# A change to a kernel

A Trainium2 kernel in raw Bass. Each change is traced through the code before it is run; then its result is given, and at the end why.

## The inputs

From the reference program:

~~~python
kernel_name = 'mk_gps_d1_gnn_r8_33d41a'
~~~

The reference program's inputs, by name, type and shape:

~~~text
x: float32 [6250, 256]
src: int32 [100000]
dst: int32 [100000]
L0_gnn_W: float32 [256, 256]
L0_mix_wq: float32 [256, 256]
L0_mix_bq: float32 [256]
L0_mix_wk: float32 [256, 256]
L0_mix_bk: float32 [256]
L0_mix_wv: float32 [256, 256]
L0_mix_bv: float32 [256]
L0_mix_wo: float32 [256, 256]
L0_mix_bo: float32 [256]
L0_ffn_Wr: float32 [256, 8]
L0_ffn_br: float32 [8]
L0_ffn_ln_g: float32 [8, 256]
L0_ffn_ln_b: float32 [8, 256]
L0_ffn_W1: float32 [8, 256, 1024]
L0_ffn_b1: float32 [8, 1024]
L0_ffn_W2: float32 [8, 1024, 256]
L0_ffn_b2: float32 [8, 256]
~~~

## The kernel

This version passes the check below. Parts that the changes do not touch are left out, as marked.

~~~python
import concourse.bass as bass
from concourse import mybir
from contextlib import ExitStack
F32, BF16, I32, I16 = mybir.dt.float32, mybir.dt.bfloat16, mybir.dt.int32, mybir.dt.int16
ALU = mybir.AluOpType
ACT = mybir.ActivationFunctionType
AX = mybir.AxisListType
P = 128
N_NODES = 6250
D = 256
KD = D // P
NT = -(-N_NODES // P)
# ... lines 13 to 15 left out
LN_EPS = 1e-5
# ... lines 17 to 32 left out
UNROLL = 4
BATCHES = 4
ROWS_MAX = (N_EDGES + (ROW - 1) * NT * P) // ROW
CHUNKS_MAX = (ROWS_MAX + (RPC - 1) * NT) // RPC
STEPS = -(-CHUNKS_MAX // (BATCHES * UNROLL))
CHUNKS = STEPS * BATCHES * UNROLL
CG = 8
CPAD = CG * P
E = 8
TOPK = 2
H = 1024
# ... lines 44 to 49 stand in the diff
CT_DVE = 28
# ... lines 51 to 56 stand in the diff
    def __init__(self, eng, sem):
        self.eng, self.sem, self.count = eng, sem, 0
    def add(self, ins):
        self.count += 1
        return ins.then_inc(self.sem, 1)
    def sync(self):
        self.eng.wait_ge(self.sem, self.count)
    def link(self, ins):
        self.add(ins)
        self.sync()
def when(eng, tick, sem, value):
    if not isinstance(value, int):
        eng.wait_ge(sem, value)
        eng.sem_inc(tick, 1)
    elif value > 0:
        eng.wait_ge(sem, value)
def tiles(eng, body, slots=2):
    for t in range(slots):
        body(t, t)
    with eng.Fori(1, NT // slots) as i:
        for s in range(slots):
            body(i * slots + s, s)
    for t in range(NT // slots * slots, NT):
        body(t, t % slots)
def gps_layer(nc, x, src, dst, src_rest, dst_rest, gnn_w, wq, bq, wkv, bkv, wo, bo,
              wr, br, ln_gT, ln_bT, w1, b1, w2, b2, out):
    ctx = ExitStack()
    with ctx:
        def sb(name, words, dt=F32):
            return ctx.enter_context(nc.sbuf_tensor(name, [P, words], dt))
        def sem(name):
            return ctx.enter_context(nc.semaphore(name))
# ... lines 89 to 93 left out
        token_x = dram("token_x", [NT * P, D], F32)
        slot_y = dram("slot_y", [SLOTS, D], F32)
        bias_rows = dram("bias_rows", [E, 3, D], BF16)
# ... lines 97 to 99 left out
        ACC = sb("ACC", (NT + 1) * D)
        CONST = sb("CONST", 4 * P)
        SMALL = sb("SMALL", 27 * 50)
        BIG = sb("BIG", 5650)
        S1, S2 = KD * NT * P, NT * D
        def piece(area, at, n, dt=F32):
            words = n if dt in (F32, I32) else (n + 1) // 2
            ap = area[:, at:at + words]
            return ap if dt == F32 else ap.bitcast(dt)
        def grid(area, at, a, b, dt=F32):
            return piece(area, at, a * b, dt).rearrange("p (a b) -> p a b", b=b)
        ident, iota, tri, ones = (CONST[:, k * P:(k + 1) * P] for k in range(4))
        acc = grid(ACC, 0, NT + 1, D)
        def small(k, n=NT, dt=F32):
            return piece(SMALL, 50 * k, n, dt)
        rstd, nmr, mask, dinv, junk = (small(k) for k in range(5))
        gate0, gate1 = small(5), small(6)
        place0, place1 = small(7, NT, I32), small(8, NT, I32)
        bqc, pcol = small(9, KD), piece(SMALL, 452, 1)
        g_s, b_s = grid(SMALL, 454, KD, E), grid(SMALL, 470, KD, E)
        col = [small(k, 50) for k in range(10, 24)]
        rstd2a, rstd2, nmr2 = (small(k) for k in range(24, 27))
# ... lines 122 to 152 left out
        NH = P // DEPTH
# ... lines 154 to 163 left out
        OH = [grid(area, at + UNROLL * P * s, UNROLL, P) for area, at in ((BIG, 4098), (W2A, S2 + 2 * CHUNKS)) for s in range(2)]
        tile_row = W2A[0:1, S2 + 2976:S2 + 2976 + CPAD // 2].bitcast(I16)
        idx_s = [piece(W2A, S2 + 3784 + UNROLL * s, UNROLL, I32) for s in range(BATCHES)]
        NE = NT * E
        logits, pick0, pick1, both = (grid(BIG, NE * k, NT, E) for k in range(4))
        tmp, rank, totals, runs = (grid(BIG, NE * k, NT, E) for k in range(4, 8))
        x2 = [piece(BIG, 3136 + 256 * s, D) for s in range(4)]
        x2T = [grid(BIG, NE * 4 + 256 * s, KD, P) for s in range(4)]
        wr_s, br_s = grid(BIG, 5448, KD, E), piece(BIG, 5464, E)
        stats2 = grid(BIG, 5150, NT, 6)
        expert_m8 = grid(BIG, 4192, NT, E)
        exp_tot, exp_tiles, exp_base, slot_e, exp_i = (piece(BIG, 4592 + 16 * k, E) for k in range(5))
        expI = piece(BIG, 4680, E, I32)
        xs2 = [piece(BIG, NE + 256 * s, D) for s in range(4)]
# ... lines 178 to 182 left out
        slot_at, slot_tile, token_tile = (piece(BIG, 5100 + 50 * k, PICKS, BF16) for k in range(3))
        row_1 = piece(BIG, 5250, 1)
        zero_row = BIG[0:1, 5260:5260 + ST].bitcast(BF16)
# ... lines 186 to 191 stand in the diff
        w1_s = W1A[:, :].rearrange("p (e k n) -> p e k n", e=E, k=KD)
        x_in = [piece(area, at + 256 * s, D) for area, at in ((BIG, 0), (SMALL, 820)) for s in range(2)]
        x_inT = [grid(BIG, 512 + 256 * s, KD, P) for s in range(2)]
        w1_now = grid(BIG, 1024, KD, H)
        hidT = [grid(BIG, 3072 + H * s, KH, P) for s in range(2)]
# ... lines 197 to 204 left out
        B = [ctx.enter_context(nc.psum_tensor(f"B{k}", [P, 512], F32)) for k in range(8)]
        tk_v, tk_a, tk_t, tk_g, tk_s = (sem(n) for n in ("tk_v", "tk_a", "tk_t", "tk_g", "tk_s"))
# ... lines 207 to 215 left out
        bn_done, pairs_ready = sem("bn_done"), sem("pairs_ready")
        oh_ready, oh_free = sem("oh_ready"), sem("oh_free")
        std_in, std_out = sem("std_in"), sem("std_out")
# ... lines 219 to 226 left out
        q_terms, q_ps, q_mixed, q_mixedT_ps, q_mixedT, q_out, q_added = (
            sem("q_terms"), sem("q_ps"), sem("q_mixed"), sem("q_mixedT_ps"), sem("q_mixedT"), sem("q_out"), sem("q_added"))
        raw_in, unpacked, unp_T, unp_out = sem("raw_in"), sem("unpacked"), sem("unp_T"), sem("unp_out")
# ... lines 230 to 242 stand in the diff
        xs_ready, xs_out = sem("xs_ready"), [sem(f"xs_out{s}") for s in range(4)]
        pc_ready, pc_used, tokens_ps, slots_ready, zero_ready = sem("pc_ready"), sem("pc_used"), sem("tokens_ps"), sem("slots_ready"), sem("zero_ready")
        ones3_ready = sem("ones3_ready")
# ... lines 246 to 254 left out
        def _(sp):
# ... lines 256 to 275 left out
            for k in range(TPARTS):
                sp.wait_ge(table_ready, k + 1)
                ts_ = slice(k * TPART, (k + 1) * TPART)
                sp.dma_start(table.rearrange("(t p) d -> p t d", p=P)[:, ts_, :], acc[:, ts_, :]).then_inc(table_out, 16)
            sp.dma_start(wo_s, wo.rearrange("(k p) n -> p k n", p=P)).then_inc(wo_in, 16)
            for s in range(2):
                sp.wait_ge(scat[s], 16 * GR * ((NG + 1 - s) // 2))
            sp.wait_ge(kv_done, NT)
            sp.wait_ge(ctile_out, 16)
# ... lines 285 to 310 stand in the diff
            sp.wait_ge(slot_e_out, 16)
            sp.dma_start(expert_row, slot_experts.rearrange("(o p) -> o p", o=1)).then_inc(slot_e_in, 16)
            sp.wait_ge(slot_e_in, 16)
            def expert_of(t):
                return nc.sync.value_load(expert_row[0:1, bass.ds(t, 1)], min_val=0, max_val=E - 1)
            def load_y_bias(t, s):
                e = expert_of(t)
                when(sp, tk_s, y_ps, t - 1)
                sp.dma_start(y_bias[s], bias_rows[bass.ds(e, 1), :, :].rearrange("o s n -> (o s) n")).then_inc(y_bias_in[s], 16)
            def send_y(t, s):
                when(sp, tk_s, y_ready, t + 1)
# ... lines 322 to 324 left out
            with sp.Fori(0, (ST - 3) // 2) as i:
# ... lines 326 to 341 left out
        def _(pool):
# ... lines 343 to 345 left out
            pool.sem_inc(consts_ready, 1)
# ... lines 347 to 361 left out
            pool.sem_inc(consts_ready, 1)
# ... lines 363 to 368 left out
            with pool.Fori(0, NG // 2) as i:
# ... lines 370 to 373 left out
            def gather_batch(n, h):
                when(pool, tk_g, idx_ready, n + 1)
                for u in range(UNROLL):
                    if u % 2 == 0:
                        when(pool, tk_g, seg, (n - BATCHES) * UNROLL + u + 2)
                    pool.indirect_dma_start(G[h][:, u, :], None, table,
                                            bass.IndirectOffsetOnAxis(ap=idx_s[h][:, u:u + 1], axis=0)).then_inc(gath[h], 16)
            for h in range(BATCHES):
                gather_batch(h, h)
            with pool.Fori(1, STEPS) as i:
# ... lines 384 to 390 stand in the diff
                                        bass.IndirectOffsetOnAxis(ap=x_idx[s], axis=0)).then_inc(xs_in[s], 16)
            with pool.Fori(0, ST // 4) as i:
                for s in range(4):
# ... lines 394 to 402 left out
            tiles(pool, combine, 4)
        @block.vector
        def _(dve):
            ch = Chain(dve, dve_steps)
            def tt(o, a, b, op):
                return dve.tensor_tensor(o, a, b, op)
            def ts(o, a, s1, op0, s2=None, op1=ALU.bypass):
                return dve.tensor_scalar(o, a, s1, s2, op0, op1)
# ... lines 411 to 416 left out
            dve.sem_inc(pads_set, 1)
# ... lines 418 to 427 left out
            dve.sem_inc(tile_of_ready, 1)
# ... lines 429 to 435 left out
            with dve.Fori(0, CT_DVE // 7) as i:
                for u in range(7):
# ... lines 438 to 440 left out
                    if u != 0:
                        dve.drain()
# ... lines 443 to 452 left out
            dve.sem_inc(counts_ready, 1)
# ... lines 454 to 480 left out
            dve.sem_inc(ctile_ready, 1)
            dve.wait_ge(ctile_T, 1)
            ch.link(dve.tensor_copy(CT_row, B[6][0:CG, 128:256]))
            dve.sem_inc(ctile_row, 1)
            def half_stats(st6):
                mean, var, dm = col[9], col[10], col[11]
                ch.add(tt(mean[:, 0:NT], st6[:, :, 1], st6[:, :, 4], ALU.add))
                ch.add(tt(dm[:, 0:NT], st6[:, :, 1], st6[:, :, 4], ALU.subtract))
                ch.add(tt(var[:, 0:NT], st6[:, :, 2], st6[:, :, 5], ALU.add))
                ch.sync()
                ch.add(ts(mean[:, 0:NT], mean[:, 0:NT], 0.5, ALU.mult))
                ch.add(tt(dm[:, 0:NT], dm[:, 0:NT], dm[:, 0:NT], ALU.mult))
                ch.add(ts(var[:, 0:NT], var[:, 0:NT], 1.0 / D, ALU.mult))
                ch.sync()
                ch.link(dve.scalar_tensor_tensor(out=var[:, 0:NT], in0=dm[:, 0:NT], scalar=0.25, in1=var[:, 0:NT],
                                                 op0=ALU.mult, op1=ALU.add))
                return mean, var
# ... lines 498 to 505 left out
            def sort_group(g, s, first, hist):
                for u in range(GSTEPS):
                    eight = sorted_g[:, 8 * u:8 * u + 8]
                    dve.max(eight, work)
                    dve.drain()
# ... lines 511 to 513 left out
                    dve.drain()
                when(dve, tk_v, scat[s], (g - s) * (8 * GR))
                ts(stage_raw[s], sorted_i, MASK, ALU.bitwise_xor, MASK, ALU.bitwise_and)
                dve.drain()
                ts(row_tileI, stage_raw[s][:, ::ROW], CODE + 7, ALU.logical_shift_right)
                dve.drain()
                dve.tensor_copy(row_tile, row_tileI)
                dve.drain()
                tt(lookup, row_tile.unsqueeze(2).to_broadcast([P, GR, NT + 1]),
                   iota[:, 0:NT + 1].unsqueeze(1).to_broadcast([P, GR, NT + 1]), ALU.is_equal)
                dve.drain()
                tt(lookup, lookup, off.unsqueeze(1).to_broadcast([P, GR, NT + 1]), ALU.mult)
                dve.drain()
                dve.tensor_reduce(row_sum, lookup, axis=AX.X, op=ALU.add)
                dve.drain()
                tt(row_at[s], row_sum, row_k, ALU.add).then_inc(stage_ready, 1)
                dve.drain()
                ts(row_k, row_k, float(GR), ALU.add)
                dve.drain()
# ... lines 533 to 535 left out
            def stats_of(first, n, per):
                with dve.Fori(0, n // per) as i:
                    for u in range(per):
                        t = i * per + (first + u)
                        dve.bn_stats(stats_x[:, bass.ds(t, 1), :], xr[:, bass.ds(t, 1), :]).then_inc(bn_done, 1)
# ... lines 541 to 543 left out
            dve.wait_ge(bn_done, NT)
            mean, var = half_stats(stats_x)
            ch.link(ts(var[:, 0:NT], var[:, 0:NT], LN_EPS, ALU.add))
            dve.sem_inc(std_in, 1)
            dve.wait_ge(std_out, 1)
            ch.link(dve.reciprocal(rstd, col[12][:, 0:NT]))
            ch.link(dve.scalar_tensor_tensor(out=nmr, in0=mean[:, 0:NT], scalar=-1.0, in1=rstd, op0=ALU.mult, op1=ALU.mult))
            dve.sem_inc(norm_ready, 1)
# ... lines 552 to 559 left out
            dve.sem_inc(std_in, 1)
            dve.wait_ge(std_out, 2)
# ... lines 562 to 578 left out
            dve.sem_inc(kvbd_ready, 1)
            def divide(t):
# ... lines 581 to 585 left out
                dve.drain()
                dve.reciprocal(q_den, q_den)
                dve.drain()
                tt(mixed.rearrange("p (g h d) -> p g h d", g=KD, h=NH), res[:, :, 0:P].rearrange("p g (h d) -> p g h d", h=NH),
                   den.unsqueeze(3).to_broadcast([P, KD, NH, DEPTH]), ALU.mult).then_inc(q_mixed, 1)
            def add_attention(t):
                when(dve, tk_v, q_out, t + 1)
                xt = xr[:, bass.ds(t, 1), :].rearrange("p o d -> p (o d)")
                tt(xt, xt, B[7][:, 0:D], ALU.add).then_inc(q_added, 1)
# ... lines 595 to 602 left out
            dve.sem_inc(unpacked, 1)
# ... lines 604 to 609 left out
            dve.sem_inc(unp_out, 1)
            dve.wait_ge(tile_row_in, 16)
            def add_sums(n, h):
                _, at = nc.values_load_multi_w_load_instructions(
                    tile_row[0:1, bass.ds(n * UNROLL, UNROLL)], engines=[mybir.EngineType.DVE], min_val=0, max_val=NT * D)
                when(dve, tk_v, seg, (n + 1) * UNROLL)
                for u in range(UNROLL):
                    a = ACC[:, bass.ds(at[u], D)]
# ... lines 618 to 623 stand in the diff
                    divide(i)
                add_sums(i * BATCHES + 1, 1)
                if not isinstance(i, int) or i > 0:
                    add_attention(i - 1)
                add_sums(i * BATCHES + 2, 2)
                add_sums(i * BATCHES + 3, 3)
            add_step(0)
# ... lines 631 to 671 stand in the diff
            ch.link(dve.tensor_copy(bias_b[:, 1, :], bias_r))
# ... lines 673 to 683 stand in the diff
            full = [P, NT, E]
            ch.link(tt(logits, B[4][:, 0:NE].rearrange("p (t e) -> p t e", e=E), br_s.unsqueeze(1).to_broadcast(full), ALU.add))
            ch.add(ts(slot_e, iota[:, 0:E], -float(E), ALU.add))
            ch.sync()
            ch.link(dve.tensor_copy(expert_m8, slot_e.unsqueeze(1).to_broadcast(full)))
# ... lines 689 to 695 stand in the diff
                ch.link(tt(tmp, tmp, expert_m8, ALU.mult))
                ch.link(dve.tensor_reduce(which, tmp, axis=AX.X, op=ALU.min))
                ch.link(tt(pick, expert_m8, which.unsqueeze(2).to_broadcast(full), ALU.is_equal))
# ... lines 699 to 702 left out
            dve.sem_inc(pick_ready, 1)
            ch.link(tt(second, second, best, ALU.subtract))
            dve.sem_inc(gap_ready, 1)
            dve.wait_ge(gap_exp, 1)
            ch.link(ts(gate0, gate1, 1.0, ALU.add))
            ch.link(dve.reciprocal(gate0, gate0))
            ch.link(tt(gate1, gate1, gate0, ALU.mult))
# ... lines 710 to 714 left out
            for e in range(E):
# ... lines 716 to 729 left out
            dve.sem_inc(slot_e_ready, 1)
# ... lines 731 to 750 left out
            dve.sem_inc(zero_ready, 1)
# ... lines 752 to 757 left out
            def slot_digits(g, s):
# ... lines 759 to 762 left out
                dve.drain()
# ... lines 764 to 766 left out
                dve.drain()
                dve.sem_inc(pc_ready, 1)
# ... lines 769 to 778 left out
            dve.sem_inc(slots_ready, 1)
            ch.link(dve.memset(ones3, 1.0))
            dve.sem_inc(ones3_ready, 1)
# ... lines 782 to 784 left out
            dve.sem_inc(pairs_ready, 1)
            def load_w1(t):
                e = nc.vector.value_load(expert_row[0:1, bass.ds(t, 1)], min_val=0, max_val=E - 1)
                when(dve, tk_v, hid_ps, t)
                dve.tensor_copy(w1_now, W1A[:, bass.ds(e * (KD * H), KD * H)].rearrange("p (k n) -> p k n", k=KD)
                                ).then_inc(w1_now_ready, 1)
# ... lines 791 to 816 left out
            def combine(t, s):
                when(dve, tk_v, pair_in[s], (t - s) * 8 + 32)
                when(dve, tk_v, o_sent[s], (t - s) * 4)
                at = acc[:, bass.ds(t, 1), :].rearrange("p o d -> p (o d)")
                dve.scalar_tensor_tensor(out=o_s[s], in0=y0[s], scalar=gate0[:, bass.ds(t, 1)], in1=at,
                                         op0=ALU.mult, op1=ALU.add)
                dve.drain()
# ... lines 824 to 827 left out
        def _(act):
            ch = Chain(act, act_steps)
            def cp(o, i, fn=ACT.Copy, **kw):
                return nc.scalar.activation(o, i, fn, **kw)
            act.wait_ge(tile_of_ready, 1)
            for k in range(NT - CT_DVE + 1):
                cp(sign_scratch[k % 2], tile_of, ACT.Sign, bias=sign_bias[:, k:k + 1], accum_out=signs[:, k:k + 1])
                if k:
                    act.drain()
            act.sem_inc(signs_ready, 1)
            act.wait_ge(std_in, 1)
            cp(col[12][:, 0:NT], col[10][:, 0:NT], ACT.Sqrt).then_inc(std_out, 1)
            act.wait_ge(norm_ready, 1)
            act.wait_ge(weights_in, 96)
            def normalize(t, s):
                when(act, tk_a, t_ready, t - 1)
                xt = xr[:, bass.ds(t, 1), :].rearrange("p o d -> p (o d)")
                cp(xn[s], xt, ACT.Identity, scale=rstd[:, bass.ds(t, 1)], bias=nmr[:, bass.ds(t, 1)]).then_inc(xn_ready, 1)
            def transposed(t, s):
                when(act, tk_a, t_ready, t + 1)
                when(act, tk_a, hq_ready, t - 1)
                cp(xnT[s], B[0][:, s * D:(s + 1) * D].rearrange("p (g n) -> p g n", g=KD)).then_inc(xnT_ready, 1)
            def keys_values(t):
# ... lines 851 to 854 left out
                act.drain()
# ... lines 856 to 860 left out
                act.drain()
                act.sem_inc(kvfm_ready, 1)
            def features_queries(t):
                when(act, tk_a, hq_ready, t + 1)
                cp(acc[:, bass.ds(t, 1), :].rearrange("p o d -> p (o d)"), B[2][:, 0:D])
                for g in range(KD):
                    last = cp(q_all[:, g, bass.ds(t * P, P)], B[2][:, D + g * P:D + (g + 1) * P], ACT.Identity,
                              bias=bqc[:, g:g + 1])
                last.then_inc(proj_out, 1)
# ... lines 870 to 883 left out
            act.wait_ge(std_in, 2)
            cp(col[12][:, 0:NT], col[9][:, 0:NT], ACT.Sqrt).then_inc(std_out, 1)
            act.wait_ge(wo_in, 16)
            def query_terms(t):
# ... lines 888 to 892 left out
                act.drain()
                cp(q_exp, q_neg, ACT.Exp, scale=-1.0).then_inc(q_terms, 1)
            def transposed_mix(t):
                when(act, tk_a, q_mixedT_ps, t + 1)
                when(act, tk_a, q_out, t)
                cp(mixedT, B[4][:, 0:D].rearrange("p (g n) -> p g n", g=KD)).then_inc(q_mixedT, 1)
            def indices(n, h):
                when(act, tk_a, gath[h], (n - h) * (16 * UNROLL // BATCHES))
                act.copy(idx_s[h], dst_T[:, bass.ds(n * UNROLL, UNROLL)]).then_inc(idx_ready, 1)
                when(act, tk_a, seg, (n - BATCHES + 1) * UNROLL)
                for u in range(UNROLL):
                    cp(OH[h][:, u, :], iota, ACT.Abs, bias=lo_neg[:, bass.ds(n * UNROLL + u, 1)])
                act.drain()
                cp(OH[h], OH[h], ACT.Relu, scale=-1.0, bias=ones[:, 0:1]).then_inc(onehot_ready, 1)
            def index_step(i):
                if not isinstance(i, int) or i < NT:
                    query_terms(i)
                for h in range(BATCHES):
                    if h == 3 and (not isinstance(i, int) or i > 0):
                        transposed_mix(i - 1)
                    indices(i * BATCHES + h, h)
            act.wait_ge(unp_out, 1)
            index_step(0)
            with act.Fori(1, NT) as i:
                index_step(i)
            index_step(NT)
# ... lines 919 to 944 stand in the diff
                when(act, tk_a, hid_ps, t + 1)
                when(act, tk_a, y_ps, t - 1)
                for c in range(KH):
                    last = cp(hidT[s][:, c, :], B[2 * s + c // 4][:, c % 4 * P:(c % 4 + 1) * P], ACT.Gelu,
                              bias=hid_bias[:, bass.ds(e * KH + c, 1)])
                last.then_inc(hid_ready, 1)
            def index(t, s):
                when(act, tk_a, xsT_ps, t - 3)
# ... lines 953 to 960 left out
            with act.Fori(1, ST // 4 - 1) as i:
# ... lines 962 to 976 left out
        def _(pe):
            mm = nc.tensor.matmul
# ... lines 979 to 981 left out
            mm(B[6][:, 64:64 + NT + 1], ones, col[2], start=True, stop=True).then_inc(prefix_ready, 1)
            pe.wait_ge(ctile_ready, 1)
            nc.tensor.transpose(B[6][0:CG, 128:256], col[10][:, 0:CG], ident).then_inc(ctile_T, 1)
# ... lines 985 to 989 left out
            def transpose_x(t, s):
                when(pe, tk_t, xn_ready, t + 1)
                when(pe, tk_t, xnT_ready, t - 1)
                for k in range(KD):
                    last = nc.tensor.transpose(B[0][:, s * D + k * P:s * D + (k + 1) * P], xn[s][:, k * P:(k + 1) * P], ident)
                last.then_inc(t_ready, 1)
            def keys_values(t, s):
# ... lines 997 to 999 left out
                for k in range(KD):
                    last = mm(B[1][:, :], xnT[s][:, k, :], wkv_s[:, k, :], start=False, stop=k == KD - 1)
                last.then_inc(kv_ready, 1)
            def features_queries(t, s):
# ... lines 1004 to 1006 left out
                for g in range(KD):
                    for k in range(KD):
                        last = mm(B[2][:, D + g * P:D + (g + 1) * P], wq_s[:, k, g * P:(g + 1) * P], xnT[s][:, k, :],
                                  start=k == 0, stop=k == KD - 1)
                last.then_inc(hq_ready, 1)
            def sum_kv(t):
                when(pe, tk_t, kvfm_ready, t + 1)
                for g in range(KD):
                    for kk in (kb, kc):
                        last = mm(B[3 + g][:, 0:P + 1], kk[:, g * P:(g + 1) * P], vbuf[:, g, :], start=False, stop=False)
                last.then_inc(kv_done, 1)
# ... lines 1018 to 1024 left out
            def histogram(t, s):
                when(pe, tk_t, oh_ready, t + 1)
                for b in range(HB):
                    last = mm(B[5][:, 0:NT], oh_lo[s][:, :, b], oh_hi[s][:, :, b], start=False, stop=False)
                last.then_inc(oh_free, 1)
# ... lines 1030 to 1033 left out
            mm(B[5][:, 0:NT], zb[:, 0:P], zb[:, 0:NT], start=False, stop=True).then_inc(sums_done, 1)
            pe.wait_ge(unpacked, 1)
            for k in range(4):
                f = (dst_f, lo_f)[k // 2]
                for j in range(4):
                    c = (k % 2) * 4 + j
                    last = nc.tensor.transpose(B[k][:, j * P:(j + 1) * P], f[:, c * P:(c + 1) * P], ident)
                last.then_inc(unp_T, 1)
# ... lines 1042 to 1044 left out
            def query_products(t):
                when(pe, tk_t, q_terms, t + 1)
                for g in range(KD):
                    for k, term in enumerate((q_exp, q_relu)):
                        last = mm(B[5][:, g * D:g * D + P + NH], term[:, g * P:(g + 1) * P], kv_ext[:, g, :],
                                  start=k == 0, stop=k == 1)
                last.then_inc(q_ps, 1)
            def transpose_mix(t):
                when(pe, tk_t, q_mixed, t + 1)
                for g in range(KD):
                    last = nc.tensor.transpose(B[4][:, g * P:(g + 1) * P], mixed[:, g * P:(g + 1) * P], ident)
                last.then_inc(q_mixedT_ps, 1)
            def mix_out(t):
# ... lines 1058 to 1060 left out
                for g in range(KD):
                    last = mm(B[7][:, 0:D], mixedT[:, g, :], wo_s[:, g, :], start=False, stop=g == KD - 1)
                last.then_inc(q_out, 1)
            def sum_chunks(n, h):
                when(pe, tk_t, gath[h], (n - h) * (16 * UNROLL // BATCHES) + 16 * UNROLL)
                when(pe, tk_t, onehot_ready, n + 1)
                when(pe, tk_t, added, n - 1)
                for u in range(UNROLL):
                    mm(B[h % 2 * 2 + u // 2][:, (u % 2) * D:(u % 2 + 1) * D], OH[h][:, u, :], G[h][:, u, :],
                       start=True, stop=True).then_inc(seg, 1)
            def sum_step(i):
                attend = not isinstance(i, int) or i < NT
                sum_chunks(i * BATCHES, 0)
                if attend:
                    query_products(i)
                sum_chunks(i * BATCHES + 1, 1)
                if not isinstance(i, int) or i > 0:
                    mix_out(i - 1)
                sum_chunks(i * BATCHES + 2, 2)
                if attend:
                    transpose_mix(i)
                sum_chunks(i * BATCHES + 3, 3)
            sum_step(0)
# ... lines 1084 to 1123 stand in the diff
            mm(B[3][:, 0:NE], ones, flat, start=True, stop=True).then_inc(ranks_ps, 1)
            def slot_tokens(g, s):
                when(pe, tk_t, pc_ready, g + 1)
                for c in range(PC):
                    last = mm(B[5][:, 0:2 * ST], pc_at[s][:, :, c], pc_tokens[:, :, c], start=False, stop=False)
                last.then_inc(pc_used, 1)
            pe.wait_ge(zero_ready, 1)
            mm(B[5][:, 0:2 * ST], zero_row[:, 0:P], zero_row[:, 0:2 * ST], start=True, stop=False)
            slot_tokens(0, 0)
            with pe.Fori(0, PICKS // PC // 2) as i:
                slot_tokens(i * 2 + 1, 1)
                slot_tokens(i * 2 + 2, 0)
            mm(B[5][:, 0:2 * ST], zero_row[:, 0:P], zero_row[:, 0:2 * ST], start=False, stop=True).then_inc(tokens_ps, 1)
# ... lines 1137 to 1139 left out
            pe.wait_ge(w2_in, 16)
            pe.wait_ge(bias_out, 16)
            def expert_of(t):
                return nc.tensor.value_load(expert_row[0:1, bass.ds(t, 1)], min_val=0, max_val=E - 1)
            def inputs(t, s):
                when(pe, tk_t, xs_in[s], (t - s) * 4 + 16)
                when(pe, tk_t, xsT_ready, t - 1)
                for k in range(KD):
                    last = nc.tensor.transpose(B[6][:, s % 2 * D + k * P:s % 2 * D + (k + 1) * P],
                                               x_in[s][:, k * P:(k + 1) * P], ident)
                last.then_inc(xsT_ps, 1)
            def first_product(t, s):
# ... lines 1152 to 1154 left out
                for c in range(KH):
                    for k in range(KD):
                        last = mm(B[2 * s + c // 4][:, c % 4 * P:(c % 4 + 1) * P], w1_now[:, k, c * P:(c + 1) * P],
                                  x_inT[s][:, k, :], start=k == 0, stop=k == KD - 1)
                last.then_inc(hid_ps, 1)
            def second_product(t, s):
# ... lines 1161 to 1165 left out
                for k in range(KH):
                    last = mm(B[7][:, 0:D], hidT[s][:, k, :], W2A[:, bass.ds(e * (KH * D) + k * D, D)],
                              start=False, stop=k == KH - 1)
                last.then_inc(y_ps, 1)
# ... lines 1170 to 1208 left out
~~~

## The check

Each version is built for the chip and then run in the instruction-level simulator with its race detector on. The run must end, and the outputs must be finite and agree with the reference within bounds. A version can fail by a data race, a semaphore race, a deadlock, NaN or inf, wrong values, a read of memory that it has not written, or a refusal by the build. The simulator fills memory that was never written with NaN and refuses most reads of bytes that still belong to an earlier tile. The race detector takes semaphore waits and drains, with what follows from them, as order. Queue order serves between TensorE's matmuls and transposes, except in the row-tile case below; on another engine it does not order a compute instruction's write after an earlier compute instruction's read, whatever the distance. It also counts as data races, when nothing orders them, two engines on one PSUM bank and 32-partition quadrant, reads included; two matmuls from different row tiles of one tiling mode into one bank and quadrant; and two Pool instructions in which different Q7 cores both read or both write the same 16 partitions, the cores being counted from each operand's start partition. A wait on an engine's compute instruction covers its earlier compute instructions. Most reads of SBUF or PSUM bytes last written under another tensor's name are refused, padding included.

## Change 1, to the kernel above

~~~diff
--- before.py
+++ after.py
@@ -44,6 +44,9 @@
 KH = H // P
 ST = (N_NODES * TOPK - E) // P + E
 SLOTS = ST * P
+RG = 7
+RSLOT = [u % 4 for u in range(RG)]
+RLAG = [next(k for k in range(1, RG + 1) if RSLOT[u - k] == RSLOT[u]) for u in range(RG)]
 PICKS = TOPK * NT
 PC = 14
 assert EC % NT == 0 and SORTN % (8 * GSTEPS) == 0 and NT % 4 == 1 and ST % 2 == 1
@@ -51,6 +54,7 @@
 HG = 4
 assert NG == 15 and NT == 12 * HG + 1 and GSTEPS >= 2 * HG - 1
 assert SORTN >= EC + NT * (ROW - 1) and CPAD * RPC >= SORTN // ROW * P + (NT + 1) * (RPC - 1)
+assert NT % RG == 0 and STEPS >= NT + 2 + 2 * E // BATCHES and min(RLAG) >= 3
 assert PICKS % PC == 0 and PC % 2 == 0 and (PICKS // PC) % 2 == 1 and ST % 4 == 1
 assert NT * D < 1 << 15 and NT < STEPS and CHUNKS_MAX <= CHUNKS <= CPAD and PAD < 1 << CODE
 class Chain:
@@ -186,6 +190,9 @@
         tok_f = piece(BIG, 2688, ST)
         slot_token, x_idx = piece(SMALL, 700, ST, I32), [piece(SMALL, 810 + s, 1, I32) for s in range(4)]
         slot_eI = piece(BIG, 4690, 1, I32)
+        b_one_flat = piece(BIG, 5122, KD * E * E)
+        b_one = b_one_flat.rearrange("p (k e m) -> p k e m", k=KD, e=E)
+        b1_rows = [BIG[0:E, at:at + H // 2] for at in (2592, 4544)]
         bias_f, bias_r = BIG[0:E, 4160:4160 + D], BIG[0:E, 4160 + D:4160 + 2 * D]
         bias_b = BIG[0:E, 4160 + 2 * D:4160 + 2 * D + 3 * D // 2].bitcast(BF16).rearrange("e (s n) -> e s n", s=3)
         hid_bias, b1_s = piece(SMALL, 500, E * KH), piece(SMALL, 600, E * KH)
@@ -230,13 +237,14 @@
         idx_ready, gath, onehot_ready, seg, added = (
             sem("idx_ready"), [sem(f"gath{s}") for s in range(BATCHES)], sem("onehot_ready"), sem("seg"), sem("added"))
         w1_in, w2_in, lnb_in, w1_now_ready, b1_ps, bias_in, bias_ready, bias_out = (
-            sem("w1_in"), sem("w2_in"), sem("lnb_in"), sem("w1_now_ready"), sem("b1_ps"), sem("bias_in"),
+            [sem(f"w1_in{e}") for e in range(E)], sem("w2_in"), sem("lnb_in"), sem("w1_now_ready"), sem("b1_ps"), sem("bias_in"),
             sem("bias_ready"), sem("bias_out"))
         w1_scaled = sem("w1_scaled")
         x_done = sem("x_done")
         router_in, norm2_ready = sem("router_in"), sem("norm2_ready")
-        x2_ready, x2T_ps, x2T_ready, logit_ps = (
-            sem("x2_ready"), sem("x2T_ps"), sem("x2T_ready"), sem("logit_ps"))
+        x2_ready, x2T_ps, x2T_even, x2T_odd, logit_ps = (
+            sem("x2_ready"), sem("x2T_ps"), sem("x2T_even"), sem("x2T_odd"), sem("logit_ps"))
+        b_one_ready, b1_rows_ready, b1T_ps = sem("b_one_ready"), sem("b1_rows_ready"), sem("b1T_ps")
         pick_ready, gap_ready, gap_exp, ranks_ps, places_ready = (
             sem("pick_ready"), sem("gap_ready"), sem("gap_exp"), sem("ranks_ps"), sem("places_ready"))
         slot_e_ready, slot_e_out, slot_e_in = sem("slot_e_ready"), sem("slot_e_out"), sem("slot_e_in")
@@ -285,26 +293,30 @@
             sp.dma_start(raw3, edge_rows.rearrange("(j p a) r -> p j (a r)", p=P, a=RPC)).then_inc(raw_in, 16)
             sp.dma_start(tile_row, chunk_tiles.rearrange("(o n) -> o n", o=1)).then_inc(tile_row_in, 16)
             sp.wait_ge(q_added, NT)
+            sp.dma_start(g_s, ln_gT.rearrange("(k p) e -> p k e", p=P)).then_inc(lnb_in, 16)
+            sp.dma_start(b_s, ln_bT.rearrange("(k p) e -> p k e", p=P)).then_inc(lnb_in, 16)
+            sp.dma_start(b1_s, b1).then_inc(lnb_in, 16)
             for e in range(E):
                 if e:
                     sp.wait_ge(seg, (NT * BATCHES + 2 * e) * UNROLL)
-                sp.dma_start(w1_s[:, e], w1.rearrange("e (k p) n -> p e k n", p=P)[:, e]).then_inc(w1_in, 16)
-            sp.dma_start(g_s, ln_gT.rearrange("(k p) e -> p k e", p=P)).then_inc(lnb_in, 16)
-            sp.dma_start(b_s, ln_bT.rearrange("(k p) e -> p k e", p=P)).then_inc(lnb_in, 16)
-            sp.dma_start(b1_s, b1).then_inc(lnb_in, 16)
+                sp.dma_start(w1_s[:, e], w1.rearrange("e (k p) n -> p e k n", p=P)[:, e]).then_inc(w1_in[e], 16)
             sp.wait_ge(cleared_edges, 16)
-            sp.wait_ge(x_done, 1)
+            sp.wait_ge(added, BATCHES * STEPS)
             sp.dma_start(bias_f, b2).then_inc(bias_in, 16)
             sp.dma_start(wr_s, wr.rearrange("(k p) e -> p k e", p=P)).then_inc(router_in, 16)
             sp.dma_start(br_s, br.to_broadcast([P, E])).then_inc(router_in, 16)
+            sp.wait_ge(bias_ready, 1)
+            sp.dma_start(bias_rows, bias_b).then_inc(bias_out, 16)
+            def store_group(g):
+                for u in range(RG):
+                    t, r = g * RG + u, RSLOT[u]
+                    when(sp, tk_s, xs_ready, t + 1)
+                    sp.dma_start(token_x[bass.ds(t * P, P), :], xs2[r]).then_inc(xs_out[r], 16)
+            with sp.Fori(0, NT // RG) as g:
+                store_group(g)
+            sp.wait_ge(x_done, 1)
             sp.dma_start(W2A[:, :].rearrange("p (e c n) -> p e c n", e=E, c=KH),
                          w2.rearrange("e (c p) n -> p e c n", p=P)).then_inc(w2_in, 16)
-            sp.wait_ge(bias_ready, 1)
-            sp.dma_start(bias_rows, bias_b).then_inc(bias_out, 16)
-            def store_x(t, s):
-                when(sp, tk_s, xs_ready, t + 1)
-                sp.dma_start(token_x[bass.ds(t * P, P), :], xs2[s]).then_inc(xs_out[s], 16)
-            tiles(sp, store_x, 4)
             sp.wait_ge(slot_e_ready, 1)
             with nc.allow_non_contiguous_dma(reason="one expert number per partition"):
                 sp.dma_start(slot_experts.rearrange("(p o) -> p o", o=1), slot_eI).then_inc(slot_e_out, 16)
@@ -384,7 +396,7 @@
                 for h in range(BATCHES):
                     gather_batch(i * BATCHES + h, h)
             for s in range(4):
-                pool.wait_ge(xs_out[s], 16 * ((NT + 3 - s) // 4))
+                pool.wait_ge(xs_out[s], 16 * RSLOT.count(s) * (NT // RG))
             def gather_x(t, s):
                 when(pool, tk_g, x_idx_ready, t + 1)
                 pool.indirect_dma_start(x_in[s], None, token_x,
@@ -618,6 +630,15 @@
                     tt(a, a, B[h % 2 * 2 + u // 2][:, (u % 2) * D:(u % 2 + 1) * D], ALU.add)
                     dve.drain()
                 dve.sem_inc(added, 1)
+            def shift_columns():
+                dve.wait_ge(lnb_in, 48)
+                dve.memset(b_one_flat, 0.0)
+                dve.drain()
+                for k in range(KD):
+                    for e in range(E):
+                        dve.tensor_copy(b_one[:, k, e, e:e + 1], b_s[:, k, e:e + 1])
+                dve.drain()
+                dve.sem_inc(b_one_ready, 1)
             def add_step(i):
                 add_sums(i * BATCHES, 0)
                 if not isinstance(i, int) or i < NT:
@@ -631,41 +652,88 @@
             with dve.Fori(1, NT) as i:
                 add_step(i)
             add_step(NT)
-            with dve.Fori(NT + 1, STEPS) as i:
+            for h in range(BATCHES):
+                add_sums((NT + 1) * BATCHES + h, h)
+            shift_columns()
+            with dve.Fori(NT + 2, STEPS) as i:
                 for h in range(BATCHES):
                     add_sums(i * BATCHES + h, h)
+            dve.wait_ge(b1_ps, 1)
+            for n in range(2):
+                last = dve.tensor_copy(b1_rows[n], B[5 + n][0:E, :])
+            last.then_inc(b1_rows_ready, 1)
             dve.wait_ge(q_added, NT)
             def residual(t):
                 a = acc[:, bass.ds(t, 1), :].rearrange("p o d -> p (o d)")
                 xt = xr[:, bass.ds(t, 1), :].rearrange("p o d -> p (o d)")
                 return dve.scalar_tensor_tensor(out=a, in0=a, scalar=dinv[:, bass.ds(t, 1)], in1=xt, op0=ALU.mult, op1=ALU.add)
-            with dve.Fori(0, NT // 7) as i:
-                for u in range(7):
-                    residual(i * 7 + u)
-                dve.drain()
-                for u in range(7):
-                    t = i * 7 + u
-                    dve.bn_stats(stats2[:, bass.ds(t, 1), :], acc[:, bass.ds(t, 1), :]).then_inc(bn_done, 1)
-            dve.sem_inc(x_done, 1)
-            dve.wait_ge(bn_done, 2 * NT)
-            mean, var = half_stats(stats2)
-            ch.link(ts(col[13][:, 0:NT], var[:, 0:NT], LN_EPS, ALU.add))
-            dve.sem_inc(std_in, 1)
-            dve.wait_ge(std_out, 3)
-            ch.link(dve.reciprocal(rstd, col[12][:, 0:NT]))
-            ch.add(dve.scalar_tensor_tensor(out=nmr, in0=mean[:, 0:NT], scalar=-1.0, in1=rstd, op0=ALU.mult, op1=ALU.mult))
-            ch.link(tt(col[13][:, 0:NT], rstd, rstd, ALU.mult))
-            ch.link(tt(col[13][:, 0:NT], col[13][:, 0:NT], var[:, 0:NT], ALU.mult))
-            ch.link(ts(col[13][:, 0:NT], col[13][:, 0:NT], LN_EPS, ALU.add))
-            dve.sem_inc(std_in, 1)
-            dve.wait_ge(std_out, 4)
-            ch.link(dve.reciprocal(rstd2a, col[12][:, 0:NT]))
-            ch.link(tt(rstd2, rstd2a, rstd, ALU.mult))
-            ch.link(tt(nmr2, rstd2a, nmr, ALU.mult))
-            dve.sem_inc(norm2_ready, 1)
-            dve.wait_ge(b1_ps, 1)
-            dve.wait_ge(lnb_in, 48)
-            ch.link(tt(hid_bias, B[6][:, 0:E * KH], b1_s, ALU.add))
+            def residuals(g, us):
+                for u in us:
+                    residual(g * RG + u)
+            def statistics(g, us):
+                for u in us:
+                    t = g * RG + u
+                    dve.bn_stats(stats2[:, bass.ds(t, 1), :], acc[:, bass.ds(t, 1), :])
+            def norms(g):
+                def part(a):
+                    return a[:, bass.ds(g * RG, RG)]
+                st6 = stats2[:, bass.ds(g * RG, RG), :]
+                sums, dm, var, r2, std, root = (col[k][:, 0:RG] for k in range(8, 14))
+                stt = dve.scalar_tensor_tensor
+                tt(sums, st6[:, :, 1], st6[:, :, 4], ALU.add)
+                tt(dm, st6[:, :, 1], st6[:, :, 4], ALU.subtract)
+                tt(var, st6[:, :, 2], st6[:, :, 5], ALU.add)
+                dve.drain()
+                stt(out=dm, in0=dm, scalar=0.25, in1=dm, op0=ALU.mult, op1=ALU.mult)
+                dve.drain()
+                stt(out=var, in0=var, scalar=1.0 / D, in1=dm, op0=ALU.mult, op1=ALU.add)
+                dve.drain()
+                ts(root, var, LN_EPS, ALU.add).then_inc(std_in, 1)
+                when(dve, tk_v, std_out, g * 2 + 3)
+                dve.reciprocal(part(rstd), std)
+                dve.drain()
+                stt(out=part(nmr), in0=sums, scalar=-0.5, in1=part(rstd), op0=ALU.mult, op1=ALU.mult)
+                tt(r2, part(rstd), part(rstd), ALU.mult)
+                dve.drain()
+                tt(r2, r2, var, ALU.mult)
+                dve.drain()
+                ts(root, r2, LN_EPS, ALU.add).then_inc(std_in, 1)
+                when(dve, tk_v, std_out, g * 2 + 4)
+                dve.reciprocal(r2, std)
+                dve.drain()
+                tt(part(rstd2), r2, part(rstd), ALU.mult)
+                tt(part(nmr2), r2, part(nmr), ALU.mult).then_inc(norm2_ready, 1)
+                dve.drain()
+            def transposed_x2(g, u):
+                t, r = g * RG + u, RSLOT[u]
+                when(dve, tk_v, x2T_ps, t + 1)
+                when(dve, tk_v, logit_ps, t - RLAG[u] + 1)
+                dve.tensor_copy(x2T[r], B[r][:, 0:D].rearrange("p (g n) -> p g n", g=KD)).then_inc(x2T_even, 1)
+            def group(g, last=False):
+                if not last:
+                    residuals(g + 1, range(4))
+                transposed_x2(g, 0)
+                if not last:
+                    residuals(g + 1, range(4, RG))
+                    dve.drain()
+                    statistics(g + 1, range(2))
+                transposed_x2(g, 2)
+                if not last:
+                    statistics(g + 1, range(2, RG))
+                    dve.drain()
+                transposed_x2(g, 4)
+                if not last:
+                    norms(g + 1)
+                transposed_x2(g, 6)
+            residuals(0, range(RG))
+            dve.drain()
+            statistics(0, range(RG))
+            dve.drain()
+            norms(0)
+            group(0)
+            dve.wait_ge(b1T_ps, 1)
+            ch.link(tt(hid_bias.rearrange("p (e c) -> p e c", e=E), B[7][:, 0:E * KH].rearrange("p (c e) -> p e c", e=E),
+                       b1_s.rearrange("p (e c) -> p e c", e=E), ALU.add))
             dve.wait_ge(bias_in, 16)
             ch.link(dve.tensor_copy(bias_b[:, 0, :], bias_f))
             ch.link(tt(bias_r, bias_f, bias_b[:, 0, :], ALU.subtract))
@@ -673,11 +741,10 @@
             ch.link(tt(bias_r, bias_r, bias_b[:, 1, :], ALU.subtract))
             ch.link(dve.tensor_copy(bias_b[:, 2, :], bias_r))
             dve.sem_inc(bias_ready, 1)
-            def route(t, s):
-                when(dve, tk_v, x2T_ps, t + 1)
-                when(dve, tk_v, logit_ps, t - 3)
-                dve.tensor_copy(x2T[s], B[s][:, 0:D].rearrange("p (g n) -> p g n", g=KD)).then_inc(x2T_ready, 1)
-            tiles(dve, route, 4)
+            with dve.Fori(1, NT // RG - 1) as g:
+                group(g)
+            dve.sem_inc(x_done, 1)
+            group(NT // RG - 1, True)
             dve.wait_ge(logit_ps, NT)
             dve.wait_ge(router_in, 32)
             dve.wait_ge(bias_out, 16)
@@ -689,7 +756,7 @@
             best, which = col[9][:, 0:NT], col[10][:, 0:NT]
             second = col[11][:, 0:NT]
             for s in range(4):
-                dve.wait_ge(xs_out[s], 16 * ((NT + 3 - s) // 4))
+                dve.wait_ge(xs_out[s], 16 * RSLOT.count(s) * (NT // RG))
             for k, (top, pick) in enumerate(((best, pick0), (second, pick1))):
                 ch.link(dve.tensor_reduce(top, logits, axis=AX.X, op=ALU.max))
                 ch.link(tt(tmp, logits, top.unsqueeze(2).to_broadcast(full), ALU.is_equal))
@@ -919,26 +986,41 @@
             with act.Fori(NT + 1, STEPS) as i:
                 for h in range(BATCHES):
                     indices(i * BATCHES + h, h)
-            act.wait_ge(std_in, 3)
-            cp(col[12][:, 0:NT], col[13][:, 0:NT], ACT.Sqrt).then_inc(std_out, 1)
-            act.wait_ge(std_in, 4)
-            cp(col[12][:, 0:NT], col[13][:, 0:NT], ACT.Sqrt).then_inc(std_out, 1)
-            act.wait_ge(norm2_ready, 1)
-            def normalize2(t, s):
-                when(act, tk_a, x2T_ps, t - 3)
-                xt = acc[:, bass.ds(t, 1), :].rearrange("p o d -> p (o d)")
-                cp(x2[s], xt, ACT.Identity, scale=rstd[:, bass.ds(t, 1)], bias=nmr[:, bass.ds(t, 1)]).then_inc(x2_ready, 1)
-                when(act, tk_a, xs_out[s], (t - s) * 4)
-                cp(xs2[s], xt, ACT.Identity, scale=rstd2[:, bass.ds(t, 1)], bias=nmr2[:, bass.ds(t, 1)]).then_inc(xs_ready, 1)
-            tiles(act, normalize2, 4)
+            def transposed_x2(g, u):
+                t, r = g * RG + u, RSLOT[u]
+                when(act, tk_a, x2T_ps, t + 1)
+                when(act, tk_a, logit_ps, t - RLAG[u] + 1)
+                cp(x2T[r], B[r][:, 0:D].rearrange("p (g n) -> p g n", g=KD)).then_inc(x2T_odd, 1)
+            def root(k):
+                when(act, tk_a, std_in, k + 3)
+                cp(col[12][:, 0:RG], col[13][:, 0:RG], ACT.Sqrt).then_inc(std_out, 1)
+            root(0)
+            root(1)
+            def norm_group(g, last=False):
+                when(act, tk_a, norm2_ready, g + 1)
+                for u in range(RG):
+                    t, r = g * RG + u, RSLOT[u]
+                    when(act, tk_a, x2T_ps, t - RLAG[u] + 1)
+                    xt = acc[:, bass.ds(t, 1), :].rearrange("p o d -> p (o d)")
+                    cp(x2[r], xt, ACT.Identity, scale=rstd[:, bass.ds(t, 1)], bias=nmr[:, bass.ds(t, 1)]).then_inc(x2_ready, 1)
+                    when(act, tk_a, xs_out[r], (g * RSLOT.count(r) + u // 4) * 16)
+                    cp(xs2[r], xt, ACT.Identity, scale=rstd2[:, bass.ds(t, 1)], bias=nmr2[:, bass.ds(t, 1)]).then_inc(xs_ready, 1)
+                    if u % 2 == 0 and u > 0:
+                        transposed_x2(g, u - 1)
+                    if u in (4, 5) and not last:
+                        root((g + 1) * 2 + u - 4)
+            norm_group(0)
+            with act.Fori(1, NT // RG - 1) as g:
+                norm_group(g)
+            norm_group(NT // RG - 1, True)
+            act.wait_ge(gap_ready, 1)
+            cp(gate1, col[11][:, 0:NT], ACT.Exp).then_inc(gap_exp, 1)
             act.wait_ge(b1_ps, 1)
             act.wait_ge(lnb_in, 48)
             for e in range(E):
                 for k in range(KD):
                     last = cp(w1_s[:, e, k, :], w1_s[:, e, k, :], scale=g_s[:, k, e:e + 1])
             last.then_inc(w1_scaled, 1)
-            act.wait_ge(gap_ready, 1)
-            cp(gate1, col[11][:, 0:NT], ACT.Exp).then_inc(gap_exp, 1)
             act.wait_ge(slot_e_in, 16)
             def expert(t, s):
                 e = nc.scalar.value_load(expert_row[0:1, bass.ds(t, 1)], min_val=0, max_val=E - 1)
@@ -1084,40 +1166,47 @@
             with pe.Fori(1, NT) as i:
                 sum_step(i)
             sum_step(NT)
-            with pe.Fori(NT + 1, STEPS) as i:
-                for h in range(BATCHES):
-                    sum_chunks(i * BATCHES + h, h)
-            pe.wait_ge(lnb_in, 48)
-            pe.wait_ge(w1_in, 16 * E)
-            for e in range(E):
-                for c in range(KH):
+            for h in range(BATCHES):
+                sum_chunks((NT + 1) * BATCHES + h, h)
+            pe.wait_ge(b_one_ready, 1)
+            for n in range((NT + 2) * BATCHES, STEPS * BATCHES):
+                sum_chunks(n, n % BATCHES)
+                e, half = divmod(n - (STEPS * BATCHES - 2 * E), 2)
+                if e >= 0:
+                    pe.wait_ge(w1_in[e], 16)
                     for k in range(KD):
-                        last = mm(B[6][:, e * KH + c:e * KH + c + 1], w1_s[:, e, k, c * P:(c + 1) * P], b_s[:, k, e:e + 1],
-                                  start=k == 0, stop=k == KD - 1)
+                        last = mm(B[5 + half][0:E, :], b_one[:, k, e, :], w1_s[:, e, k, half * 512:(half + 1) * 512],
+                                  start=e == 0 and k == 0, stop=e == E - 1 and k == KD - 1)
             last.then_inc(b1_ps, 1)
+            pe.wait_ge(b1_rows_ready, 1)
+            for c in range(KH):
+                last = nc.tensor.transpose(B[7][:, c * E:(c + 1) * E], b1_rows[c // 4][:, c % 4 * P:(c % 4 + 1) * P],
+                                           ident[0:E, 0:E])
+            last.then_inc(b1T_ps, 1)
             pe.wait_ge(router_in, 32)
-            def transpose_x2(t, s):
+            def transpose_x2(t, u):
+                r = RSLOT[u]
                 when(pe, tk_t, x2_ready, t + 1)
-                when(pe, tk_t, x2T_ready, t - 3)
                 for k in range(KD):
-                    last = nc.tensor.transpose(B[s][:, k * P:(k + 1) * P], x2[s][:, k * P:(k + 1) * P], ident)
+                    last = nc.tensor.transpose(B[r][:, k * P:(k + 1) * P], x2[r][:, k * P:(k + 1) * P], ident)
                 last.then_inc(x2T_ps, 1)
-            def route(t, s):
-                if not isinstance(t, int) or t + 2 < NT:
-                    transpose_x2(t + 2, (s + 2) % 4)
-                when(pe, tk_t, x2T_ready, t + 1)
-                for k in range(KD):
-                    last = mm(B[4][:, bass.ds(t * E, E)], x2T[s][:, k, :], wr_s[:, k, :], start=k == 0, stop=k == KD - 1)
-                last.then_inc(logit_ps, 1)
+            def route_group(g, last_group=False):
+                for u in range(RG):
+                    t, r = g * RG + u, RSLOT[u]
+                    if not last_group or u + 2 < RG:
+                        transpose_x2(t + 2, (u + 2) % RG)
+                    if u % 2 == 0:
+                        when(pe, tk_t, x2T_even, g * ((RG + 1) // 2) + u // 2 + 1)
+                    else:
+                        when(pe, tk_t, x2T_odd, g * (RG // 2) + u // 2 + 1)
+                    for k in range(KD):
+                        last = mm(B[4][:, bass.ds(t * E, E)], x2T[r][:, k, :], wr_s[:, k, :], start=k == 0, stop=k == KD - 1)
+                    last.then_inc(logit_ps, 1)
             transpose_x2(0, 0)
             transpose_x2(1, 1)
-            for t in range(4):
-                route(t, t)
-            with pe.Fori(1, NT // 4 - 1) as i:
-                for s in range(4):
-                    route(i * 4 + s, s)
-            for t in range(NT - 5, NT):
-                route(t, t % 4)
+            with pe.Fori(0, NT // RG - 1) as g:
+                route_group(g)
+            route_group(NT // RG - 1, True)
             pe.wait_ge(pick_ready, 1)
             flat = both.rearrange("p t e -> p (t e)")
             mm(B[2][:, 0:NE], tri, flat, start=True, stop=True)
~~~

### Trace

1. Hunks in order.
 - Constants: `RG = 7`, `RSLOT`, `RLAG`.
 - Asserts on `NT % RG`, `STEPS` and `RLAG`.
 - New BIG views: `b_one_flat` 5122..5250, `b1_rows` at 2592..3104 and 4544..5056 on 8 partitions.
 - Semaphores: `w1_in` becomes a list, `x2T_ready` splits into `x2T_even`/`x2T_odd`, `b_one_ready`, `b1_rows_ready` and `b1T_ps` are added.
 - SP: lnb loads move before w1, bias loads wait on `added`, the `bias_rows` store moves ahead of the x stores, the x stores run in groups of 7, the W2 load goes last.
 - Pool: `xs_out` totals.
 - DVE: `shift_columns`, `b1_rows` copies, grouped residual/stats/norms/x2T copies, `bias_ready` after `group(0)`, new `x_done` position.
 - ACT: grouped normalisation with `root` calls, half the x2T copies, w1 scaling moved after the gate Exp.
 - PE: b1 product into B5/B6 among the chunk sums, transposes into B7, grouped routing in B0..B4.

2. Constants. NT = 49, so 7 groups. RSLOT = [0,1,2,3,0,1,2]. With Python's negative indices RLAG is 3,3,3 for u = 0..2, 7 for u = 3, and 4,4,4 for u = 4..6. The minimum is 3 as asserted. Slots 0, 1, 2 are used 14 times and slot 3 seven times, 49 in all, which matches `16 * RSLOT.count(s) * (NT // RG)`.

3. Is `b_one` on live bytes? The BIG one-hot buffers run 4098..5122, so 5122 is the first free word after them. `stats2` (5150..5444) overlaps it, yet DVE passes `dve.wait_ge(b1_ps, 1)` before any `bn_stats`. The memset covers all 128 words and a drain precedes the column copies. Column e of `b_one[:, k, e, :]` is nonzero only at e, so row e of B5/B6 collects expert e's product. Occupants in left-out lines cannot be checked.

4. `b1_rows` at 2592 begins where `x2T` ends (1568 + 1024) and stops before `x2` at 3136. The second, 4544..5056, overlaps `bias_r` and `bias_b`. DVE writes those only after `dve.wait_ge(b1T_ps, 1)`, when PE has finished reading `b1_rows`. `bias_f` (4160..4416) is clear of it, and its DMA follows `sp.wait_ge(added, BATCHES * STEPS)`, which comes after the last one-hot read.

5. The b1 product. The assert gives STEPS >= 55, so expert 0 starts at chunk 4·STEPS − 16 >= 204. SP's load for expert e needs `seg` at (196 + 2e)·4, which PE has already issued by chunk 204 + 2e. `w1_in[e]` therefore arrives. One `start` opens each of B5 and B6 and nothing else on PE opens a group there in between. On this evidence PE reaches `b1_ps`, DVE raises `b1_rows_ready`, and PE raises `b1T_ps`.

6. The first group on DVE: `residuals(0, range(RG))`, statistics, then `norms(0)`. Two `std_out` increments came earlier, so `norms(0)` waits for 3 and 4. ACT's `root(0)` and `root(1)` wait for `std_in` 3 and 4 and supply them. `norm2_ready` becomes 1, ACT enters `norm_group(0)`, and DVE enters `group(0)`.

7. ACT in `norm_group(0)`, `g` a Python 0. The store wait is `when(act, tk_a, xs_out[r], (g * RSLOT.count(r) + u // 4) * 16)`. For u = 0..3 the value is 0, so there is no wait. For u = 4, r = 0, the value is (0 + 1)·16 = 16. ACT writes `x2[0]` for t = 4 (after `x2T_ps` >= 4 − 4 + 1 = 1), bumps `x2_ready` to 5, and then holds until `xs_out[0]` reaches 16. Who raises that?

8. Only `store_group` on SP: `sp.dma_start(token_x[...], xs2[r]).then_inc(xs_out[r], 16)`. SP's order before it is: wait `added`, three loads, `sp.wait_ge(bias_ready, 1)`, the `bias_rows` store, then `with sp.Fori(0, NT // RG) as g:`. No x store goes out before `bias_ready` is 1, since a wait stands in the issuing sequencer's stream and, as the Trainium skill's DMA page says, semaphore waits happen on that sequencer before dispatch.

9. Who raises `bias_ready`? DVE, with `dve.sem_inc(bias_ready, 1)`, after `group(0)`, the `b1T_ps` wait and the bias copies. Can `group(0)` finish without a store of tile 0? Its copies for u = 0, 2 and 4 need `x2T_ps` 1, 3 and 5. ACT's x2 writes for tiles 0..4 precede its halt, so PE can transpose t = 4. Its u = 4 copy also needs `logit_ps` >= 1, available from even tile 0. DVE thus reaches `norms(1)`.

10. `norms(1)` raises `std_in` to 5 and waits for `std_out` >= 1·2 + 3 = 5. ACT supplies it by `root((g + 1) * 2 + u - 4)` at u = 4, which stands after that iteration's `xs_out` wait and `xs2` write. ACT is still at the wait for 16. Even without `norms(1)`, `transposed_x2(0, 6)` needs `x2T_ps` 7, hence `x2_ready` 7, which ACT gives only at u = 6.

11. Could another path break the cycle? Pool only waits on `xs_out`. DVE's other use of `xs_out` is also a wait, after routing. SP has one stream, and the printed lines show no other `bias_ready` increment. The `xs2` slots number four, so tile 4 must reuse tile 0's slot. The cycle is ACT (u = 4, `xs_out[0]`) → SP (`bias_ready`) → DVE (`std_out` 5) → ACT. It depends on no timing.

12. Remaining places, briefly. `x_done` follows `group(5)`, which drains `residuals(6)`, so the W2 load over `xr` is ordered. Logit waits use 4·g and 3·g counts matching four even and three odd copies per group. B0..B3 reuse: transposing t + 2 follows the matmul of t − 1, whose x2T copy has been waited for; RLAG >= 3 supports that. The lnb loads now land earlier in SMALL: `b1_s` (600..664) lies on `col[2]`, whose printed reads are in the prefix stage long before; the left-out lines show no more.

13. Weighing. The printed lines up to the first router group show no earlier fault, while the three-engine cycle is met on every schedule at tile 4 of group 0. The forecast is a run that stops with ACT, SP and DVE waiting on each other, PE and Pool behind them.

Verdict before the run: it deadlocks (chance of passing: 3 in 100).

### Result

The version deadlocked.

~~~text
DeadlockException: Deadlock detected!
simulate(): machine quiescent with 14 timeline(s) still parked — deadlock:
  Core 0: DVE waits for ACT, ACT waits for SP, SP waits for DVE.
  The program has branches, so an instruction said to be still to come may never run.
  Core 0: DVE is stuck at I-3531 (Reciprocal, kernel.py:693): std_out (Sem128) is 4 and must be >= 5. ACT I-5218 (Activation, kernel.py:898) would add 1, but comes 2 instructions after I-5214, where ACT is stuck; 3 more instructions would add to it.
  Co
~~~

## Trying a fix

Step 11 found this ring. The message agrees: DVE is at the `reciprocal` in `norms(1)` with `std_out` 4, needing 5; ACT's `root(2)` comes 2 instructions later. The message is cut after that. Moving the `bias_ready` wait and `bias_rows` store behind the `store_group` loop breaks it.

~~~diff
--- before.py
+++ after.py
@@ -306,6 +306,4 @@
             sp.dma_start(wr_s, wr.rearrange("(k p) e -> p k e", p=P)).then_inc(router_in, 16)
             sp.dma_start(br_s, br.to_broadcast([P, E])).then_inc(router_in, 16)
-            sp.wait_ge(bias_ready, 1)
-            sp.dma_start(bias_rows, bias_b).then_inc(bias_out, 16)
             def store_group(g):
                 for u in range(RG):
@@ -315,4 +313,6 @@
             with sp.Fori(0, NT // RG) as g:
                 store_group(g)
+            sp.wait_ge(bias_ready, 1)
+            sp.dma_start(bias_rows, bias_b).then_inc(bias_out, 16)
             sp.wait_ge(x_done, 1)
             sp.dma_start(W2A[:, :].rearrange("p (e c n) -> p e c n", e=E, c=KH),
~~~

SP can now store tile 0 after `xs_ready` 1, so ACT passes `xs_out[0]` 16 and supplies `std_out` 5. The stores need nothing that waits for `bias_out`; DVE and PE wait for it only later. `bias_b`, at 4672 to 5056, is clear of `x2`, `xs2`, `x2T` and `stats2`, and `expert_m8` is written after the `bias_out` wait. The counts do not change. A second fault in the grouped routing or in left-out occupants of BIG is the remaining risk. Chance of passing: 83 in 100.

The patched version passed the check.

The run confirms that nothing printed needed the `bias_rows` store ahead of the x stores, and the check met no second fault behind the ring; the patched version was not run on a chip. The patch cures the fault by order alone. The `bias_rows` store now goes out only after the last x store has been issued. Raising `bias_ready` on DVE before `group(0)` would be another place, untested; it would hold the first group behind the bias copies.

## Why change 1 failed

The rule comes from the code: a wait in SP's stream holds every later store, so its increment must not depend on a slot that those stores free. In the kernel before the change the wait also stood before the stores, but DVE raised `bias_ready` before its `route` loop and needed nothing from them for it. The Trainium skill's page on hangs lists unsatisfiable semaphore waits as a cause, so a chip would hang too (not run).

The trace in hindsight. Steps 7 to 11 decided it, and they hold.

Step 12 is false in "`b1_s` (600..664) lies on `col[2]`": `col[2]` is 600..650, so the last 14 words lie on `col[3]`. Step 3's "before any `bn_stats`" holds only for those into `stats2`; earlier ones fill `stats_x`. Step 1's "the `bias_rows` store moves ahead of the x stores" is false: it already stood ahead of them, and it was the W2 load that moved behind them. Step 5's "SP's load for expert e needs `seg`" holds only from expert 1 on, since `if e:` leaves expert 0's load without that wait; its conclusion stands. Step 12's "Logit waits" with 4·g and 3·g are PE's waits on `x2T_even` and `x2T_odd` before the logit products; the waits on `logit_ps` in `transposed_x2` use `t - RLAG[u] + 1`.

Step 3's and step 12's buffer claims rest partly on left-out lines. The patched version has the same buffers, and its run raised no objection there.

To carry over. When a loop that reuses buffer slots is interleaved across engines, list every wait that stands before the stores freeing those slots, and check that the increment which meets it does not depend, directly or through other engines, on a slot that those stores have yet to free.
